# A change to a kernel

A Trainium2 kernel in Tile for eight cores. Each change is traced through the code before it is run; then its result is given, and at the end why.

## The inputs

From the reference program:

~~~python
kernel_name = 'mk_macaron_d1_jaxref_r8_cf4d0b'
~~~

The reference program's inputs, by name, type and shape, before any split over the cores:

~~~text
L0_attn_x: bfloat16 [32, 256, 128]
L0_attn_Wq: bfloat16 [128, 256]
L0_attn_Wk: bfloat16 [128, 256]
L0_attn_Wv: bfloat16 [128, 128]
L0_attn_Wo: bfloat16 [128, 128]
L0_ffn_W1: bfloat16 [128, 512]
L0_ffn_b1: bfloat16 [512]
L0_ffn_A1: bfloat16 [3, 128, 8]
L0_ffn_B1: bfloat16 [3, 8, 512]
L0_ffn_R1: bfloat16 [128, 3]
L0_ffn_W2: bfloat16 [512, 128]
L0_ffn_b2: bfloat16 [128]
L0_ffn_A2: bfloat16 [3, 512, 8]
L0_ffn_B2: bfloat16 [3, 8, 128]
L0_ffn_R2: bfloat16 [512, 3]
~~~

## The kernel

This version passes the check below.

~~~python
from contextlib import ExitStack
import concourse.bass as bass
from concourse import mybir
from concourse.libnrt import (
    PhysicalAddress,
    get_dma_mask_from_physical,
    logical_to_physical_core_id,
)
ACT = mybir.ActivationFunctionType
ALU = mybir.AluOpType
AX = mybir.AxisListType
F32 = mybir.dt.float32
BF16 = mybir.dt.bfloat16
NB = 4
EPS_LN = 1e-5
EPS_Z = 1e-12
def input_shard_spec():
    return {"L0_attn_x": (("core_a", "core_b", "hbm"), None, None)}
def kernel(tc, ins, outs):
    nc = tc.nc
    out = outs[0]
    x_in = ins["L0_attn_x"]
    with ExitStack() as st:
        cst = st.enter_context(tc.tile_pool(name="cst", bufs=1))
        act = st.enter_context(tc.tile_pool(name="act", bufs=1))
        wrk = st.enter_context(tc.tile_pool(name="wrk", bufs=2))
        apool = st.enter_context(tc.tile_pool(name="apool", bufs=6))
        psS = st.enter_context(tc.tile_pool(name="psS", bufs=2, space=bass.MemoryType.PSUM))
        psN = st.enter_context(tc.tile_pool(name="psN", bufs=1, space=bass.MemoryType.PSUM))
        psM = st.enter_context(tc.tile_pool(name="psM", bufs=3, space=bass.MemoryType.PSUM))
        def mm_tile(dt=F32):
            return psM.tile([128, 512], dt, name="mm", tag="mm")
        nc.scalar.preload_act_table_set("natural_log_exp_and_others")
        idn = cst.tile([128, 128], BF16, name="idn")
        nc.gpsimd.memset(idn[:], 1.0)
        nc.gpsimd.affine_select(idn[:], idn[:], pattern=[[1, 128]], compare_op=ALU.is_equal, fill=0.0, base=0, channel_multiplier=-1)
        epsl = cst.tile([128, 1], F32, name="epsl")
        nc.vector.memset(epsl[:], EPS_LN)
        b1p = cst.tile([128, 4, 512], BF16, name="b1p")
        nc.vector.memset(b1p[:], 0.0)
        b2p = cst.tile([128, 4, 128], BF16, name="b2p")
        nc.vector.memset(b2p[:], 0.0)
        zgs = cst.tile([128, 2, 8, 4, 32], BF16, name="zgs")
        nc.vector.memset(zgs[:, :, :, :, 24:32], 0.0)
        nc.vector.memset(zgs[:, :, :, :, 24:25], 1.0)
        xb = [cst.tile([128, 2, 128], BF16, name=f"xb{b}") for b in range(NB)]
        ra1 = cst.tile([128, 27], BF16, name="ra1")
        w1 = cst.tile([128, 512], BF16, name="w1")
        nc.sync.dma_start(out=xb[0][:], in_=x_in[0].rearrange("(p j) d -> p j d", j=2))
        nc.scalar.dma_start(out=ra1[:, 0:3], in_=ins["L0_ffn_R1"][:, :])
        nc.scalar.dma_start(
            out=ra1[:, 3:27].rearrange("d (e r) -> d e r", e=3),
            in_=ins["L0_ffn_A1"][:, :, :].rearrange("e d r -> d e r"),
        )
        nc.sync.dma_start(out=xb[1][:], in_=x_in[1].rearrange("(p j) d -> p j d", j=2))
        nc.scalar.dma_start(out=w1[:], in_=ins["L0_ffn_W1"][:, :])
        for j in range(2):
            nc.sync.dma_start(out=b1p[32 * j : 32 * j + 24, j, :], in_=ins["L0_ffn_B1"][:, :, :].rearrange("e r h -> (e r) h"))
            nc.sync.dma_start(out=b1p[32 * j + 24 : 32 * j + 25, j, :], in_=ins["L0_ffn_b1"][:].rearrange("(o h) -> o h", o=1))
        for b in range(2, NB):
            nc.sync.dma_start(out=xb[b][:], in_=x_in[b].rearrange("(p j) d -> p j d", j=2))
        ra2 = cst.tile([128, 4, 27], BF16, name="ra2")
        nc.scalar.dma_start(out=ra2[:, :, 0:3], in_=ins["L0_ffn_R2"][:, :].rearrange("(c p) e -> p c e", p=128))
        for e in range(3):
            nc.scalar.dma_start(
                out=ra2[:, :, 3 + 8 * e : 11 + 8 * e],
                in_=ins["L0_ffn_A2"][e].rearrange("(c p) r -> p c r", p=128),
            )
        w2 = cst.tile([128, 4, 128], BF16, name="w2")
        nc.scalar.dma_start(out=w2[:], in_=ins["L0_ffn_W2"][:, :].rearrange("(c p) d -> p c d", p=128))
        for j in range(4):
            nc.sync.dma_start(out=b2p[32 * j : 32 * j + 24, j, :], in_=ins["L0_ffn_B2"][:, :, :].rearrange("e r h -> (e r) h"))
            nc.sync.dma_start(out=b2p[32 * j + 24 : 32 * j + 25, j, :], in_=ins["L0_ffn_b2"][:].rearrange("(o h) -> o h", o=1))
        wq = cst.tile([128, 256], BF16, name="wq")
        wk = cst.tile([128, 256], BF16, name="wk")
        wv = cst.tile([128, 128], BF16, name="wv")
        wo = cst.tile([128, 128], BF16, name="wo")
        for t, n in ((wq, "Wq"), (wk, "Wk"), (wv, "Wv"), (wo, "Wo")):
            nc.sync.dma_start(out=t[:], in_=ins["L0_attn_" + n][:, :])
        for j in range(2, 4):
            nc.sync.dma_start(out=b1p[32 * j : 32 * j + 24, j, :], in_=ins["L0_ffn_B1"][:, :, :].rearrange("e r h -> (e r) h"))
            nc.sync.dma_start(out=b1p[32 * j + 24 : 32 * j + 25, j, :], in_=ins["L0_ffn_b1"][:].rearrange("(o h) -> o h", o=1))
        wqm = cst.tile([128, 2, 2, 128], BF16, name="wqm")
        nc.gpsimd.memset(wqm[:], 0.0)
        tri = cst.tile([128, 256], BF16, name="tri")
        nc.gpsimd.memset(tri[:], 1.0)
        nc.gpsimd.affine_select(tri[:], tri[:], pattern=[[1, 256]], compare_op=ALU.is_ge, fill=0.0, base=0, channel_multiplier=-1)
        ones = cst.tile([128, 128], BF16, name="ones")
        nc.gpsimd.memset(ones[:], 1.0)
        onesp = cst.tile([128, 4, 32], BF16, name="onesp")
        nc.gpsimd.memset(onesp[:], 0.0)
        for i in range(4):
            nc.gpsimd.memset(onesp[:, i, 8 * i : 8 * i + 8], 1.0)
        epsr = cst.tile([128, 128], BF16, name="epsr")
        nc.gpsimd.memset(epsr[:], 2.0 * EPS_Z / 128.0)
        selr = cst.tile([128, 512], BF16, name="selr")
        nc.gpsimd.memset(selr[:, 0:256], 0.0)
        nc.gpsimd.memset(selr[:, 256:512], 1.0)
        wqv = wq[:].rearrange("d (f r t c) -> d f r t c", f=2, r=4, t=2)
        for par in range(2):
            for hf in range(2):
                nc.gpsimd.tensor_copy(
                    wqm[:, hf, par, :].rearrange("d (r t c) -> d r t c", r=4, t=2)[:, :, par, :],
                    wqv[:, hf, :, par, :],
                )
        vpad = [cst.tile([128, 2, 16, 32], BF16, name=f"vpad{b}") for b in range(NB)]
        for b in range(NB):
            nc.gpsimd.memset(vpad[b][:], 0.0)
        def layernorm_T(src, T, name, dst=None):
            stt = wrk.tile([128, T, 6], F32, name="stt", tag=f"stt{T}")
            mv = wrk.tile([128, T, 2], F32, name="mv", tag=f"mv{T}")
            rs = wrk.tile([128, T], F32, name="rs", tag=f"rs{T}")
            xn = wrk.tile([128, T, 128], BF16, name="xn", tag=f"xn{T}")
            for t in range(T):
                nc.vector.bn_stats(stt[:, t, :], src(t))
            for t in range(T):
                nc.vector.bn_aggr(mv[:, t, :], stt[:, t, :])
            nc.scalar.activation(rs[:], mv[:, :, 1], ACT.Ln, bias=epsl[:], scale=1.0)
            nc.scalar.activation(rs[:], rs[:], ACT.Exp, scale=-0.5)
            for t in range(T):
                nc.vector.tensor_scalar(xn[:, t, :], src(t), mv[:, t, 0:1], rs[:, t : t + 1], ALU.subtract, ALU.mult)
            tp = mm_tile(BF16)
            for t in range(T):
                nc.tensor.transpose(tp[:, 128 * t : 128 * t + 128], xn[:, t, :], idn[:])
            return tp
        def gates(g, T, slot):
            mx = wrk.tile([128, T], F32, name="mx", tag=f"mx{T}")
            ee = wrk.tile([128, T, 3], F32, name="ee", tag=f"ee{T}")
            nc.vector.reduce_max(mx[:], g[:, :, 0:3], axis=AX.X)
            nc.vector.tensor_tensor(ee[:], g[:, :, 0:3], mx[:].unsqueeze(2).to_broadcast([128, T, 3]), ALU.subtract)
            nc.scalar.activation(ee[:], ee[:], ACT.Exp)
            sm = wrk.tile([128, T], F32, name="sm", tag=f"sm{T}")
            nc.vector.reduce_sum(sm[:], ee[:], axis=AX.X)
            rc = wrk.tile([128, T], F32, name="rc", tag=f"rc{T}")
            nc.vector.reciprocal(rc[:], sm[:])
            nc.vector.scalar_tensor_tensor(ee[:], ee[:], 0.125, rc[:].unsqueeze(2).to_broadcast([128, T, 3]), ALU.mult, ALU.mult)
            zg = zgs[:, slot % 2, slot // 2, 0:T, :]
            nc.vector.tensor_tensor(
                zg[:, :, 0:24].rearrange("p t (e r) -> p t e r", e=3),
                g[:, :, 3:27].rearrange("p t (e r) -> p t e r", e=3),
                ee[:].unsqueeze(3).to_broadcast([128, T, 3, 8]),
                ALU.mult,
            )
            tp = mm_tile(BF16)
            nc.tensor.transpose(tp[0 : 32 * T, 0:128], zg, idn[:])
            zt = wrk.tile([128, 128], BF16, name="zt", tag="zt")
            nc.vector.tensor_copy(zt[0 : 32 * T, :], tp[0 : 32 * T, 0:128])
            return zt
        def ffn(src, T, idx, emit):
            N = T * 128
            tp = layernorm_T(src, T, f"f{idx}")
            xnT = wrk.tile([128, N], BF16, name="xnT", tag=f"xnT{N}")
            nc.vector.tensor_copy(xnT[:], tp[:, 0:N])
            gp = mm_tile()
            g = gp[:].rearrange("p (t c) -> p t c", c=32)
            for t in range(T):
                nc.tensor.matmul(g[:, t, 0:27], lhsT=xnT[:, 128 * t : 128 * t + 128], rhs=ra1[:], start=True, stop=True)
            zt = gates(g[:, 0:T, :], T, 2 * idx)
            h = wrk.tile([128, 4, N], BF16, name="h", tag=f"h{N}")
            for c in range(4):
                hp = mm_tile()
                nc.tensor.matmul(hp[:, 0:N], lhsT=w1[:, 128 * c : 128 * c + 128], rhs=xnT[:], start=True, stop=False, skip_group_check=True)
                for t in range(T):
                    nc.tensor.matmul(
                        hp[:, 128 * t : 128 * t + 128],
                        lhsT=b1p[0 : 32 * T, t, 128 * c : 128 * c + 128],
                        rhs=zt[0 : 32 * T, :],
                        start=False,
                        stop=t == T - 1,
                        skip_group_check=True,
                    )
                nc.scalar.activation(h[:, c, :], hp[:, 0:N], ACT.Relu)
            gp = mm_tile()
            g = gp[:].rearrange("p (t c) -> p t c", c=32)
            for t in range(T):
                for c in range(4):
                    nc.tensor.matmul(g[:, t, 0:27], lhsT=h[:, c, 128 * t : 128 * t + 128], rhs=ra2[:, c, :], start=c == 0, stop=c == 3)
            zt = gates(g[:, 0:T, :], T, 2 * idx + 1)
            op = mm_tile()
            o = op[:].rearrange("p (t c) -> p t c", c=128)
            for t in range(T):
                for c in range(4):
                    nc.tensor.matmul(o[:, t, :], lhsT=h[:, c, 128 * t : 128 * t + 128], rhs=w2[:, c, :], start=c == 0, stop=False)
                nc.tensor.matmul(o[:, t, :], lhsT=zt[0 : 32 * T, :], rhs=b2p[0 : 32 * T, t, :], start=False, stop=True)
            emit(o)
        def attn(b, src, emit):
            tp = layernorm_T(src, 2, f"a{b}")
            xT = wrk.tile([128, 256], BF16, name="xT", tag="xT")
            nc.vector.tensor_copy(
                xT[:].rearrange("d (p j) -> d j p", j=2), tp[:, 0:256].rearrange("d (j p) -> d j p", j=2)
            )
            qT = wrk.tile([128, 2, 2, 256], BF16, name="qT", tag="qT")
            kT = wrk.tile([128, 2, 256], BF16, name="kT", tag="kT")
            kp = mm_tile()
            for hf in range(2):
                nc.tensor.matmul(kp[:, 256 * hf : 256 * hf + 256], lhsT=wk[:, 128 * hf : 128 * hf + 128], rhs=xT[:], start=True, stop=True)
            nc.vector.tensor_copy(kT[:].rearrange("p a b -> p (a b)"), kp[:])
            for par in range(2):
                qp = mm_tile()
                for hf in range(2):
                    nc.tensor.matmul(qp[:, 256 * hf : 256 * hf + 256], lhsT=wqm[:, hf, par, :], rhs=xT[:], start=True, stop=True)
                nc.vector.tensor_copy(qT[:, par].rearrange("p a b -> p (a b)"), qp[:])
            vp = mm_tile()
            for kb in range(2):
                nc.tensor.matmul(vp[:, 128 * kb : 128 * kb + 128], lhsT=xT[:, 128 * kb : 128 * kb + 128], rhs=wv[:], start=True, stop=True)
            vn = wrk.tile([128, 2, 128], BF16, name="vn", tag="vn")
            nc.vector.tensor_copy(vn[:].rearrange("p a b -> p (a b)"), vp[:, 0:256])
            vpd = vpad[b]
            vflat = vpd[:].rearrange("p k h c -> p (k h c)")
            dst = bass.AP(vflat.tensor, vflat.offset, [list(vflat.ap[0]), [128, 8], [40, 4], [1, 8]])
            nc.gpsimd.tensor_copy(dst, vn[:].rearrange("p k (g i e) -> p (k g) i e", g=4, i=4))
            nd = psN.tile([128, 512], F32, name="nd", tag="nd")
            def acc(o, lhsT, rhs, start=False, stop=False):
                nc.tensor.matmul(o, lhsT=lhsT, rhs=rhs, start=start, stop=stop, skip_group_check=True)
            acc(nd[:], epsr[:], selr[:], start=True)
            acc(nd[:, 0:256], vn[:, 0, :], tri[:])
            acc(nd[:, 128:256], vn[:, 1, :], tri[:, 0:128])
            acc(nd[:, 256:512], ones[:], tri[:])
            acc(nd[:, 384:512], ones[:], tri[:, 0:128])
            units = []
            for par in range(2):
                for ra, rb in ((0, 1), (2, 3), (1, 0), (3, 2)):
                    units.append(((0, ra, par), (1, rb, par)))
            prev = []
            def flush(last=False):
                seq = []
                for A, heads in prev:
                    for s, (hf, rg, par) in enumerate(heads):
                        seq.append((A, s, 8 * hf + 2 * rg + par))
                for kb, c0, c1, q0 in ((0, 0, 256, 0), (1, 256, 384, 128)):
                    for A, s, hd in seq:
                        g, i = hd // 4, hd % 4
                        acc(nd[32 * g : 32 * g + 32, q0:256], vpd[:, kb, hd, :], A[:, s, c0:c1])
                    for A, s, hd in seq:
                        g, i = hd // 4, hd % 4
                        acc(nd[32 * g : 32 * g + 32, 256 + q0 : 512], onesp[:, i, :], A[:, s, c0:c1], stop=last and kb == 1)
                prev.clear()
            for u, heads in enumerate(units):
                S = psS.tile([128, 2, 512], F32, name="S", tag="S")
                for kb, c0, c1, q0 in ((0, 0, 256, 0), (1, 256, 384, 128)):
                    for s, (hf, rg, par) in enumerate(heads):
                        nc.tensor.matmul(
                            S[:, s, c0:c1],
                            lhsT=kT[32 * rg : 32 * rg + 32, hf, 128 * kb : 128 * kb + 128],
                            rhs=qT[32 * rg : 32 * rg + 32, par, hf, q0:256],
                            start=kb == 0,
                            stop=kb == 1,
                            skip_group_check=True,
                        )
                A = apool.tile([128, 2, 384], BF16, name="A", tag="A")
                nc.scalar.activation(A[:], S[:, :, 0:384], ACT.Square, scale=0.25, bias=1.0)
                dg = A[:].rearrange("p s (a c) -> p s a c", a=3)[:, :, 0:3:2, :]
                nc.gpsimd.affine_select(dg, dg, pattern=[[0, 2], [0, 2], [1, 128]], compare_op=ALU.is_ge, fill=0.0, base=0, channel_multiplier=-1)
                prev.append((A, heads))
                if len(prev) == 2:
                    flush(u == len(units) - 1)
            rc = wrk.tile([128, 256], F32, name="rden", tag="rden")
            nc.scalar.activation(rc[:], nd[:, 256:512], ACT.Ln)
            nc.scalar.activation(rc[:], rc[:], ACT.Exp, scale=-1.0)
            yT = wrk.tile([128, 256], BF16, name="yT", tag="yT")
            nc.vector.tensor_tensor(yT[:], nd[:, 0:256], rc[:], ALU.mult)
            op = mm_tile()
            yv = yT[:].rearrange("f (p j) -> f j p", j=2)
            for j in range(2):
                nc.tensor.matmul(op[:, 128 * j : 128 * j + 128], lhsT=yv[:, j, :], rhs=wo[:], start=True, stop=True)
            emit(op[:, 0:256].rearrange("p (t c) -> p t c", c=128))
        x1 = [act.tile([128, 2, 128], F32, name=f"x1_{b}") for b in range(NB)]
        x2 = [act.tile([128, 2, 128], F32, name=f"x2_{b}") for b in range(NB)]
        xo = [act.tile([128, 2, 128], BF16, name=f"xo_{b}") for b in range(NB)]
        recv = act.tile([128, NB, 8, 2, 128], BF16, name="recv")
        outv = out.rearrange("(r b) (p j) d -> p r b j d", r=8, j=2)
        def ffn_group(idx, bs, src, res, dst):
            def emit(o):
                for k, b in enumerate(bs):
                    nc.vector.scalar_tensor_tensor(dst[b][:], o[:, 2 * k : 2 * k + 2, :], 0.5, res[b][:], ALU.mult, ALU.add)
            ffn(lambda t: src[bs[t // 2]][:, t % 2, :], 2 * len(bs), idx, emit)
        def attn_b(b):
            def emit(o):
                nc.vector.tensor_tensor(x2[b][:], o, x1[b][:], ALU.add)
            attn(b, lambda t: x1[b][:, t, :], emit)
        with tc.collective(replica_groups=[list(range(8))], shared_outs=[recv[:]], sems=NB) as cc:
            def ship(b):
                for arm in tc.SwitchCoreId([mybir.EngineType.Pool, mybir.EngineType.SP], n=128):
                    rank = arm.logical % 8
                    p0 = logical_to_physical_core_id(arm.logical - rank, 0)
                    dst = PhysicalAddress.from_phys(p0)
                    if rank == 0:
                        if b == 0:
                            cc.wait_entry_barrier(synchronizes=[recv[:]])
                        inc = 0
                        for r in range(1, 8):
                            src = logical_to_physical_core_id(arm.logical + r, 0)
                            inc += bin(get_dma_mask_from_physical(src, p0)).count("1")
                        cc.wait_inc(cc.sems[b], inc, acquire=[recv[:, b]])
                        nc.sync.dma_start(out=outv[:, 0, b], in_=xo[b][:])
                        nc.sync.dma_start(out=outv[:, 1:8, b], in_=recv[:, b, 1:8])
                    else:
                        cc.remote_dma(
                            recv[:, b, rank],
                            xo[b][:],
                            remote_sem=cc.sems[b],
                            pid=dst.pnc,
                            routing_id=dst.rid,
                            dma_engine_mask=get_dma_mask_from_physical(int(arm), p0),
                        )
            ffn_group(0, [0], xb, xb, x1)
            ffn_group(1, [1], xb, xb, x1)
            attn_b(0)
            ffn_group(2, [2, 3], xb, xb, x1)
            attn_b(1)
            attn_b(2)
            ffn_group(3, [0, 1], x2, x2, xo)
            ship(0)
            ship(1)
            attn_b(3)
            ffn_group(4, [2], x2, x2, xo)
            ship(2)
            ffn_group(5, [3], x2, x2, xo)
            ship(3)
~~~

## The check

Each version is built for the chip and then run in the instruction-level simulator with its race detector on. The run must end, and the outputs must be finite and agree with the reference within bounds. A version can fail by a data race, a semaphore race, a deadlock, NaN or inf, wrong values, a read of memory that it has not written, or a refusal by the build. The simulator fills memory that was never written with NaN and refuses most reads of bytes that still belong to an earlier tile. Tile gives a tile its slot at its first write; tiles of one tag take their slots in the order in which the code first writes them, while other ready work may be reordered; a deadlock over slots is found when the kernel is built.

## Change 1, to the kernel above

~~~diff
--- before.py
+++ after.py
@@ -16,6 +16,19 @@
 EPS_Z = 1e-12
 def input_shard_spec():
     return {"L0_attn_x": (("core_a", "core_b", "hbm"), None, None)}
+def interleave(*streams):
+    live = [[g, n, 0] for g, n in streams]
+    while live:
+        live.sort(key=lambda s: (s[2] + 0.5) / s[1])
+        s = live[0]
+        try:
+            next(s[0])
+            s[2] += 1
+        except StopIteration:
+            live.remove(s)
+def chain(*gens):
+    for g in gens:
+        yield from g
 def kernel(tc, ins, outs):
     nc = tc.nc
     out = outs[0]
@@ -23,261 +36,268 @@
     with ExitStack() as st:
         cst = st.enter_context(tc.tile_pool(name="cst", bufs=1))
         act = st.enter_context(tc.tile_pool(name="act", bufs=1))
-        wrk = st.enter_context(tc.tile_pool(name="wrk", bufs=2))
-        apool = st.enter_context(tc.tile_pool(name="apool", bufs=6))
+        wrk = st.enter_context(tc.tile_pool(name="wrk", bufs=3))
+        apool = st.enter_context(tc.tile_pool(name="apool", bufs=8))
         psS = st.enter_context(tc.tile_pool(name="psS", bufs=2, space=bass.MemoryType.PSUM))
-        psN = st.enter_context(tc.tile_pool(name="psN", bufs=1, space=bass.MemoryType.PSUM))
-        psM = st.enter_context(tc.tile_pool(name="psM", bufs=3, space=bass.MemoryType.PSUM))
-        def mm_tile(dt=F32):
-            return psM.tile([128, 512], dt, name="mm", tag="mm")
+        psF = st.enter_context(tc.tile_pool(name="psF", bufs=2, space=bass.MemoryType.PSUM))
+        psA = st.enter_context(tc.tile_pool(name="psA", bufs=1, space=bass.MemoryType.PSUM))
+        psY = st.enter_context(tc.tile_pool(name="psY", bufs=1, space=bass.MemoryType.PSUM))
+        def from_S(dt=F32):
+            return psS.tile([128, 1024], dt, name="S", tag="S")
+        def from_F(dt=F32):
+            return psF.tile([128, 512], dt, name="fm", tag="fm")
+        def from_A(dt=F32):
+            return psA.tile([128, 512], dt, name="am", tag="am")
         nc.scalar.preload_act_table_set("natural_log_exp_and_others")
         idn = cst.tile([128, 128], BF16, name="idn")
         nc.gpsimd.memset(idn[:], 1.0)
         nc.gpsimd.affine_select(idn[:], idn[:], pattern=[[1, 128]], compare_op=ALU.is_equal, fill=0.0, base=0, channel_multiplier=-1)
         epsl = cst.tile([128, 1], F32, name="epsl")
         nc.vector.memset(epsl[:], EPS_LN)
-        b1p = cst.tile([128, 4, 512], BF16, name="b1p")
-        nc.vector.memset(b1p[:], 0.0)
-        b2p = cst.tile([128, 4, 128], BF16, name="b2p")
-        nc.vector.memset(b2p[:], 0.0)
-        zgs = cst.tile([128, 2, 8, 4, 32], BF16, name="zgs")
-        nc.vector.memset(zgs[:, :, :, :, 24:32], 0.0)
-        nc.vector.memset(zgs[:, :, :, :, 24:25], 1.0)
+        b1z = cst.tile([128, 512], BF16, name="b1z")
+        nc.vector.memset(b1z[:], 0.0)
+        b2z = cst.tile([128, 128], BF16, name="b2z")
+        nc.vector.memset(b2z[:], 0.0)
+        NZ = 6
+        zgs = cst.tile([128, NZ, 2, 32], BF16, name="zgs")
+        nc.vector.memset(zgs[:, :, :, 24:32], 0.0)
+        nc.vector.memset(zgs[:, :, :, 24:25], 1.0)
         xb = [cst.tile([128, 2, 128], BF16, name=f"xb{b}") for b in range(NB)]
+        def load_x(b):
+            nc.sync.dma_start(out=xb[b][:], in_=x_in[b].rearrange("(p j) d -> p j d", j=2))
         ra1 = cst.tile([128, 27], BF16, name="ra1")
         w1 = cst.tile([128, 512], BF16, name="w1")
-        nc.sync.dma_start(out=xb[0][:], in_=x_in[0].rearrange("(p j) d -> p j d", j=2))
+        ra2 = cst.tile([128, 4, 27], BF16, name="ra2")
+        w2 = cst.tile([128, 4, 128], BF16, name="w2")
+        wq = cst.tile([128, 256], BF16, name="wq")
+        wk = cst.tile([128, 256], BF16, name="wk")
+        wv = cst.tile([128, 128], BF16, name="wv")
+        wo = cst.tile([128, 128], BF16, name="wo")
+        load_x(0)
         nc.scalar.dma_start(out=ra1[:, 0:3], in_=ins["L0_ffn_R1"][:, :])
         nc.scalar.dma_start(
             out=ra1[:, 3:27].rearrange("d (e r) -> d e r", e=3),
             in_=ins["L0_ffn_A1"][:, :, :].rearrange("e d r -> d e r"),
         )
-        nc.sync.dma_start(out=xb[1][:], in_=x_in[1].rearrange("(p j) d -> p j d", j=2))
+        load_x(1)
         nc.scalar.dma_start(out=w1[:], in_=ins["L0_ffn_W1"][:, :])
-        for j in range(2):
-            nc.sync.dma_start(out=b1p[32 * j : 32 * j + 24, j, :], in_=ins["L0_ffn_B1"][:, :, :].rearrange("e r h -> (e r) h"))
-            nc.sync.dma_start(out=b1p[32 * j + 24 : 32 * j + 25, j, :], in_=ins["L0_ffn_b1"][:].rearrange("(o h) -> o h", o=1))
-        for b in range(2, NB):
-            nc.sync.dma_start(out=xb[b][:], in_=x_in[b].rearrange("(p j) d -> p j d", j=2))
-        ra2 = cst.tile([128, 4, 27], BF16, name="ra2")
+        nc.sync.dma_start(out=b1z[0:24, :], in_=ins["L0_ffn_B1"][:, :, :].rearrange("e r h -> (e r) h"))
+        nc.sync.dma_start(out=b1z[24:25, :], in_=ins["L0_ffn_b1"][:].rearrange("(o h) -> o h", o=1))
         nc.scalar.dma_start(out=ra2[:, :, 0:3], in_=ins["L0_ffn_R2"][:, :].rearrange("(c p) e -> p c e", p=128))
         for e in range(3):
-            nc.scalar.dma_start(
+            nc.sync.dma_start(
                 out=ra2[:, :, 3 + 8 * e : 11 + 8 * e],
                 in_=ins["L0_ffn_A2"][e].rearrange("(c p) r -> p c r", p=128),
             )
-        w2 = cst.tile([128, 4, 128], BF16, name="w2")
         nc.scalar.dma_start(out=w2[:], in_=ins["L0_ffn_W2"][:, :].rearrange("(c p) d -> p c d", p=128))
-        for j in range(4):
-            nc.sync.dma_start(out=b2p[32 * j : 32 * j + 24, j, :], in_=ins["L0_ffn_B2"][:, :, :].rearrange("e r h -> (e r) h"))
-            nc.sync.dma_start(out=b2p[32 * j + 24 : 32 * j + 25, j, :], in_=ins["L0_ffn_b2"][:].rearrange("(o h) -> o h", o=1))
-        wq = cst.tile([128, 256], BF16, name="wq")
-        wk = cst.tile([128, 256], BF16, name="wk")
-        wv = cst.tile([128, 128], BF16, name="wv")
-        wo = cst.tile([128, 128], BF16, name="wo")
-        for t, n in ((wq, "Wq"), (wk, "Wk"), (wv, "Wv"), (wo, "Wo")):
+        nc.sync.dma_start(out=b2z[0:24, :], in_=ins["L0_ffn_B2"][:, :, :].rearrange("e r h -> (e r) h"))
+        nc.sync.dma_start(out=b2z[24:25, :], in_=ins["L0_ffn_b2"][:].rearrange("(o h) -> o h", o=1))
+        for t, n in ((wk, "Wk"), (wq, "Wq"), (wv, "Wv"), (wo, "Wo")):
             nc.sync.dma_start(out=t[:], in_=ins["L0_attn_" + n][:, :])
-        for j in range(2, 4):
-            nc.sync.dma_start(out=b1p[32 * j : 32 * j + 24, j, :], in_=ins["L0_ffn_B1"][:, :, :].rearrange("e r h -> (e r) h"))
-            nc.sync.dma_start(out=b1p[32 * j + 24 : 32 * j + 25, j, :], in_=ins["L0_ffn_b1"][:].rearrange("(o h) -> o h", o=1))
-        wqm = cst.tile([128, 2, 2, 128], BF16, name="wqm")
-        nc.gpsimd.memset(wqm[:], 0.0)
+        load_x(2)
+        load_x(3)
+        qz = [cst.tile([128, 2, 8, 256], BF16, name=f"qz{k}") for k in range(2)]
+        nc.gpsimd.memset(qz[0][:], 0.0)
         tri = cst.tile([128, 256], BF16, name="tri")
         nc.gpsimd.memset(tri[:], 1.0)
         nc.gpsimd.affine_select(tri[:], tri[:], pattern=[[1, 256]], compare_op=ALU.is_ge, fill=0.0, base=0, channel_multiplier=-1)
-        ones = cst.tile([128, 128], BF16, name="ones")
-        nc.gpsimd.memset(ones[:], 1.0)
-        onesp = cst.tile([128, 4, 32], BF16, name="onesp")
-        nc.gpsimd.memset(onesp[:], 0.0)
-        for i in range(4):
-            nc.gpsimd.memset(onesp[:, i, 8 * i : 8 * i + 8], 1.0)
-        epsr = cst.tile([128, 128], BF16, name="epsr")
-        nc.gpsimd.memset(epsr[:], 2.0 * EPS_Z / 128.0)
-        selr = cst.tile([128, 512], BF16, name="selr")
-        nc.gpsimd.memset(selr[:, 0:256], 0.0)
-        nc.gpsimd.memset(selr[:, 256:512], 1.0)
-        wqv = wq[:].rearrange("d (f r t c) -> d f r t c", f=2, r=4, t=2)
-        for par in range(2):
-            for hf in range(2):
-                nc.gpsimd.tensor_copy(
-                    wqm[:, hf, par, :].rearrange("d (r t c) -> d r t c", r=4, t=2)[:, :, par, :],
-                    wqv[:, hf, :, par, :],
-                )
-        vpad = [cst.tile([128, 2, 16, 32], BF16, name=f"vpad{b}") for b in range(NB)]
-        for b in range(NB):
-            nc.gpsimd.memset(vpad[b][:], 0.0)
-        def layernorm_T(src, T, name, dst=None):
-            stt = wrk.tile([128, T, 6], F32, name="stt", tag=f"stt{T}")
-            mv = wrk.tile([128, T, 2], F32, name="mv", tag=f"mv{T}")
-            rs = wrk.tile([128, T], F32, name="rs", tag=f"rs{T}")
-            xn = wrk.tile([128, T, 128], BF16, name="xn", tag=f"xn{T}")
-            for t in range(T):
+        vaug = [cst.tile([128, 2, 16, 9], BF16, name=f"vaug{k}") for k in range(2)]
+        for k in range(2):
+            nc.gpsimd.memset(vaug[k][:], 1.0)
+        nc.gpsimd.memset(qz[1][:], 0.0)
+        def layernorm_T(src, ps):
+            stt = wrk.tile([128, 2, 6], F32, name="stt")
+            mv = wrk.tile([128, 2, 2], F32, name="mv")
+            rs = wrk.tile([128, 2], F32, name="rs")
+            xn = wrk.tile([128, 2, 128], BF16, name="xn")
+            for t in range(2):
                 nc.vector.bn_stats(stt[:, t, :], src(t))
-            for t in range(T):
+            for t in range(2):
                 nc.vector.bn_aggr(mv[:, t, :], stt[:, t, :])
             nc.scalar.activation(rs[:], mv[:, :, 1], ACT.Ln, bias=epsl[:], scale=1.0)
             nc.scalar.activation(rs[:], rs[:], ACT.Exp, scale=-0.5)
-            for t in range(T):
+            for t in range(2):
                 nc.vector.tensor_scalar(xn[:, t, :], src(t), mv[:, t, 0:1], rs[:, t : t + 1], ALU.subtract, ALU.mult)
-            tp = mm_tile(BF16)
-            for t in range(T):
+            tp = ps(BF16)
+            for t in range(2):
                 nc.tensor.transpose(tp[:, 128 * t : 128 * t + 128], xn[:, t, :], idn[:])
             return tp
-        def gates(g, T, slot):
-            mx = wrk.tile([128, T], F32, name="mx", tag=f"mx{T}")
-            ee = wrk.tile([128, T, 3], F32, name="ee", tag=f"ee{T}")
+        zslot = [0]
+        def gates(g, ps):
+            mx = wrk.tile([128, 2], F32, name="mx")
+            ee = wrk.tile([128, 2, 3], F32, name="ee")
+            sm = wrk.tile([128, 2], F32, name="sm")
+            rc = wrk.tile([128, 2], F32, name="rc")
             nc.vector.reduce_max(mx[:], g[:, :, 0:3], axis=AX.X)
-            nc.vector.tensor_tensor(ee[:], g[:, :, 0:3], mx[:].unsqueeze(2).to_broadcast([128, T, 3]), ALU.subtract)
+            nc.vector.tensor_tensor(ee[:], g[:, :, 0:3], mx[:].unsqueeze(2).to_broadcast([128, 2, 3]), ALU.subtract)
             nc.scalar.activation(ee[:], ee[:], ACT.Exp)
-            sm = wrk.tile([128, T], F32, name="sm", tag=f"sm{T}")
+            yield
             nc.vector.reduce_sum(sm[:], ee[:], axis=AX.X)
-            rc = wrk.tile([128, T], F32, name="rc", tag=f"rc{T}")
             nc.vector.reciprocal(rc[:], sm[:])
-            nc.vector.scalar_tensor_tensor(ee[:], ee[:], 0.125, rc[:].unsqueeze(2).to_broadcast([128, T, 3]), ALU.mult, ALU.mult)
-            zg = zgs[:, slot % 2, slot // 2, 0:T, :]
+            nc.vector.scalar_tensor_tensor(ee[:], ee[:], 0.125, rc[:].unsqueeze(2).to_broadcast([128, 2, 3]), ALU.mult, ALU.mult)
+            zg = zgs[:, zslot[0] % NZ]
+            zslot[0] += 1
             nc.vector.tensor_tensor(
                 zg[:, :, 0:24].rearrange("p t (e r) -> p t e r", e=3),
                 g[:, :, 3:27].rearrange("p t (e r) -> p t e r", e=3),
-                ee[:].unsqueeze(3).to_broadcast([128, T, 3, 8]),
+                ee[:].unsqueeze(3).to_broadcast([128, 2, 3, 8]),
                 ALU.mult,
             )
-            tp = mm_tile(BF16)
-            nc.tensor.transpose(tp[0 : 32 * T, 0:128], zg, idn[:])
-            zt = wrk.tile([128, 128], BF16, name="zt", tag="zt")
-            nc.vector.tensor_copy(zt[0 : 32 * T, :], tp[0 : 32 * T, 0:128])
+            yield
+            tp = ps(BF16)
+            for t in range(2):
+                rep = zg[:, t, :].unsqueeze(1).to_broadcast([128, 4, 32])
+                nc.tensor.transpose(tp[:, 128 * t : 128 * t + 128], rep, idn[:])
+            zt = wrk.tile([128, 256], BF16, name="zt")
+            nc.vector.tensor_copy(zt[:], tp[:, 0:256])
+            yield
             return zt
-        def ffn(src, T, idx, emit):
-            N = T * 128
-            tp = layernorm_T(src, T, f"f{idx}")
-            xnT = wrk.tile([128, N], BF16, name="xnT", tag=f"xnT{N}")
-            nc.vector.tensor_copy(xnT[:], tp[:, 0:N])
-            gp = mm_tile()
-            g = gp[:].rearrange("p (t c) -> p t c", c=32)
-            for t in range(T):
-                nc.tensor.matmul(g[:, t, 0:27], lhsT=xnT[:, 128 * t : 128 * t + 128], rhs=ra1[:], start=True, stop=True)
-            zt = gates(g[:, 0:T, :], T, 2 * idx)
-            h = wrk.tile([128, 4, N], BF16, name="h", tag=f"h{N}")
-            for c in range(4):
-                hp = mm_tile()
-                nc.tensor.matmul(hp[:, 0:N], lhsT=w1[:, 128 * c : 128 * c + 128], rhs=xnT[:], start=True, stop=False, skip_group_check=True)
-                for t in range(T):
-                    nc.tensor.matmul(
-                        hp[:, 128 * t : 128 * t + 128],
-                        lhsT=b1p[0 : 32 * T, t, 128 * c : 128 * c + 128],
-                        rhs=zt[0 : 32 * T, :],
-                        start=False,
-                        stop=t == T - 1,
-                        skip_group_check=True,
-                    )
-                nc.scalar.activation(h[:, c, :], hp[:, 0:N], ACT.Relu)
-            gp = mm_tile()
-            g = gp[:].rearrange("p (t c) -> p t c", c=32)
-            for t in range(T):
+        def mm(o, lhsT, rhs, start, stop):
+            nc.tensor.matmul(o, lhsT=lhsT, rhs=rhs, start=start, stop=stop, skip_group_check=True)
+        FFN_STEPS = 12
+        def ffn(src, res, dst, ps):
+            tp = layernorm_T(lambda t: src[:, t, :], ps)
+            yield
+            xnT = wrk.tile([128, 256], BF16, name="xnT")
+            nc.vector.tensor_copy(xnT[:], tp[:, 0:256])
+            gp = ps()
+            g = gp[:, 0:64].rearrange("p (t c) -> p t c", c=32)
+            for t in range(2):
+                mm(g[:, t, 0:27], xnT[:, 128 * t : 128 * t + 128], ra1[:], True, True)
+            yield
+            zt = yield from gates(g, ps)
+            h = wrk.tile([128, 4, 256], BF16, name="h")
+            for c2 in range(2):
+                hp = ps()
+                for k in range(2):
+                    c = 2 * c2 + k
+                    o = hp[:, 256 * k : 256 * k + 256]
+                    mm(o, w1[:, 128 * c : 128 * c + 128], xnT[:], k == 0, False)
+                for k in range(2):
+                    c = 2 * c2 + k
+                    o = hp[:, 256 * k : 256 * k + 256]
+                    mm(o, b1z[:, 128 * c : 128 * c + 128], zt[:], False, k == 1)
+                nc.scalar.activation(h[:, 2 * c2 : 2 * c2 + 2, :].rearrange("p a b -> p (a b)"), hp[:, 0:512], ACT.Relu)
+                yield
+            gp = ps()
+            g = gp[:, 0:64].rearrange("p (t c) -> p t c", c=32)
+            for t in range(2):
                 for c in range(4):
-                    nc.tensor.matmul(g[:, t, 0:27], lhsT=h[:, c, 128 * t : 128 * t + 128], rhs=ra2[:, c, :], start=c == 0, stop=c == 3)
-            zt = gates(g[:, 0:T, :], T, 2 * idx + 1)
-            op = mm_tile()
-            o = op[:].rearrange("p (t c) -> p t c", c=128)
-            for t in range(T):
+                    mm(g[:, t, 0:27], h[:, c, 128 * t : 128 * t + 128], ra2[:, c, :], c == 0, c == 3)
+            yield
+            zt = yield from gates(g, ps)
+            op = ps()
+            o = op[:, 0:256].rearrange("p (t c) -> p t c", c=128)
+            for t in range(2):
                 for c in range(4):
-                    nc.tensor.matmul(o[:, t, :], lhsT=h[:, c, 128 * t : 128 * t + 128], rhs=w2[:, c, :], start=c == 0, stop=False)
-                nc.tensor.matmul(o[:, t, :], lhsT=zt[0 : 32 * T, :], rhs=b2p[0 : 32 * T, t, :], start=False, stop=True)
-            emit(o)
-        def attn(b, src, emit):
-            tp = layernorm_T(src, 2, f"a{b}")
-            xT = wrk.tile([128, 256], BF16, name="xT", tag="xT")
+                    mm(o[:, t, :], h[:, c, 128 * t : 128 * t + 128], w2[:, c, :], c == 0, False)
+                mm(o[:, t, :], zt[:, 128 * t : 128 * t + 128], b2z[:], False, True)
+            yield
+            nc.vector.scalar_tensor_tensor(dst[:], o, 0.5, res[:], ALU.mult, ALU.add)
+            yield
+        xTs, kTs = {}, {}
+        APRE_STEPS = 4
+        def apre(b, src, ps):
+            tp = layernorm_T(lambda t: src[:, t, :], ps)
+            yield
+            xT = wrk.tile([128, 256], BF16, name="xT")
             nc.vector.tensor_copy(
                 xT[:].rearrange("d (p j) -> d j p", j=2), tp[:, 0:256].rearrange("d (j p) -> d j p", j=2)
             )
-            qT = wrk.tile([128, 2, 2, 256], BF16, name="qT", tag="qT")
-            kT = wrk.tile([128, 2, 256], BF16, name="kT", tag="kT")
-            kp = mm_tile()
+            qp = ps()
             for hf in range(2):
-                nc.tensor.matmul(kp[:, 256 * hf : 256 * hf + 256], lhsT=wk[:, 128 * hf : 128 * hf + 128], rhs=xT[:], start=True, stop=True)
-            nc.vector.tensor_copy(kT[:].rearrange("p a b -> p (a b)"), kp[:])
-            for par in range(2):
-                qp = mm_tile()
-                for hf in range(2):
-                    nc.tensor.matmul(qp[:, 256 * hf : 256 * hf + 256], lhsT=wqm[:, hf, par, :], rhs=xT[:], start=True, stop=True)
-                nc.vector.tensor_copy(qT[:, par].rearrange("p a b -> p (a b)"), qp[:])
-            vp = mm_tile()
+                mm(qp[:, 256 * hf : 256 * hf + 256], wq[:, 128 * hf : 128 * hf + 128], xT[:], True, True)
+            qT = wrk.tile([128, 2, 256], BF16, name="qT")
+            nc.vector.tensor_copy(qT[:].rearrange("p a b -> p (a b)"), qp[:, 0:512])
+            z = qz[b % 2]
+            for h in range(8):
+                nc.sync.dma_start(out=z[16 * h : 16 * h + 16, :, h, :], in_=qT[16 * h : 16 * h + 16, :, :])
+            yield
+            kp = ps()
+            for hf in range(2):
+                mm(kp[:, 256 * hf : 256 * hf + 256], wk[:, 128 * hf : 128 * hf + 128], xT[:], True, True)
+            kT = wrk.tile([128, 2, 256], BF16, name="kT")
+            nc.scalar.copy(kT[:].rearrange("p a b -> p (a b)"), kp[:, 0:512])
+            kTs[b] = kT
+            yield
+            vp = ps()
             for kb in range(2):
-                nc.tensor.matmul(vp[:, 128 * kb : 128 * kb + 128], lhsT=xT[:, 128 * kb : 128 * kb + 128], rhs=wv[:], start=True, stop=True)
-            vn = wrk.tile([128, 2, 128], BF16, name="vn", tag="vn")
-            nc.vector.tensor_copy(vn[:].rearrange("p a b -> p (a b)"), vp[:, 0:256])
-            vpd = vpad[b]
-            vflat = vpd[:].rearrange("p k h c -> p (k h c)")
-            dst = bass.AP(vflat.tensor, vflat.offset, [list(vflat.ap[0]), [128, 8], [40, 4], [1, 8]])
-            nc.gpsimd.tensor_copy(dst, vn[:].rearrange("p k (g i e) -> p (k g) i e", g=4, i=4))
-            nd = psN.tile([128, 512], F32, name="nd", tag="nd")
-            def acc(o, lhsT, rhs, start=False, stop=False):
-                nc.tensor.matmul(o, lhsT=lhsT, rhs=rhs, start=start, stop=stop, skip_group_check=True)
-            acc(nd[:], epsr[:], selr[:], start=True)
-            acc(nd[:, 0:256], vn[:, 0, :], tri[:])
-            acc(nd[:, 128:256], vn[:, 1, :], tri[:, 0:128])
-            acc(nd[:, 256:512], ones[:], tri[:])
-            acc(nd[:, 384:512], ones[:], tri[:, 0:128])
-            units = []
-            for par in range(2):
-                for ra, rb in ((0, 1), (2, 3), (1, 0), (3, 2)):
-                    units.append(((0, ra, par), (1, rb, par)))
-            prev = []
-            def flush(last=False):
-                seq = []
-                for A, heads in prev:
-                    for s, (hf, rg, par) in enumerate(heads):
-                        seq.append((A, s, 8 * hf + 2 * rg + par))
-                for kb, c0, c1, q0 in ((0, 0, 256, 0), (1, 256, 384, 128)):
-                    for A, s, hd in seq:
-                        g, i = hd // 4, hd % 4
-                        acc(nd[32 * g : 32 * g + 32, q0:256], vpd[:, kb, hd, :], A[:, s, c0:c1])
-                    for A, s, hd in seq:
-                        g, i = hd // 4, hd % 4
-                        acc(nd[32 * g : 32 * g + 32, 256 + q0 : 512], onesp[:, i, :], A[:, s, c0:c1], stop=last and kb == 1)
-                prev.clear()
-            for u, heads in enumerate(units):
-                S = psS.tile([128, 2, 512], F32, name="S", tag="S")
-                for kb, c0, c1, q0 in ((0, 0, 256, 0), (1, 256, 384, 128)):
-                    for s, (hf, rg, par) in enumerate(heads):
-                        nc.tensor.matmul(
-                            S[:, s, c0:c1],
-                            lhsT=kT[32 * rg : 32 * rg + 32, hf, 128 * kb : 128 * kb + 128],
-                            rhs=qT[32 * rg : 32 * rg + 32, par, hf, q0:256],
-                            start=kb == 0,
-                            stop=kb == 1,
-                            skip_group_check=True,
-                        )
-                A = apool.tile([128, 2, 384], BF16, name="A", tag="A")
-                nc.scalar.activation(A[:], S[:, :, 0:384], ACT.Square, scale=0.25, bias=1.0)
-                dg = A[:].rearrange("p s (a c) -> p s a c", a=3)[:, :, 0:3:2, :]
-                nc.gpsimd.affine_select(dg, dg, pattern=[[0, 2], [0, 2], [1, 128]], compare_op=ALU.is_ge, fill=0.0, base=0, channel_multiplier=-1)
-                prev.append((A, heads))
-                if len(prev) == 2:
-                    flush(u == len(units) - 1)
-            rc = wrk.tile([128, 256], F32, name="rden", tag="rden")
-            nc.scalar.activation(rc[:], nd[:, 256:512], ACT.Ln)
-            nc.scalar.activation(rc[:], rc[:], ACT.Exp, scale=-1.0)
-            yT = wrk.tile([128, 256], BF16, name="yT", tag="yT")
-            nc.vector.tensor_tensor(yT[:], nd[:, 0:256], rc[:], ALU.mult)
-            op = mm_tile()
+                mm(vp[:, 128 * kb : 128 * kb + 128], xT[:, 128 * kb : 128 * kb + 128], wv[:], True, True)
+            nc.vector.tensor_copy(
+                vaug[b % 2][:, :, :, 0:8].rearrange("p k h e -> p (k h) e"),
+                vp[:, 0:256].rearrange("p (kh e) -> p kh e", e=8),
+            )
+            yield
+        AMAIN_STEPS = 10
+        def amain(b, x1b, x2b):
+            kT, z, va = kTs[b], qz[b % 2], vaug[b % 2]
+            vf = va[:].rearrange("p k h e -> p k (h e)")
+            yp = psY.tile([128, 512], F32, name="yp", tag="yp")
+            y = yp[:, 0:288].rearrange("p (t c) -> p t c", c=144)
+            mm(y[:, 0, :], tri[:, 0:128], vf[:, 0, :], True, False)
+            mm(y[:, 1, :], tri[:, 128:256], vf[:, 0, :], False, False)
+            mm(y[:, 1, :], tri[:, 0:128], vf[:, 1, :], False, False)
+            pend = []
+            def av(last):
+                kind, hf, h0, A = pend.pop(0)
+                for i in range(4 if kind == 0 else 8):
+                    hd = 8 * hf + h0 + i
+                    o = [y[:, t, 9 * hd : 9 * hd + 9] for t in range(2)]
+                    if kind == 0:
+                        for t in range(2):
+                            mm(o[t], A[:, 256 * i + 128 * t : 256 * i + 128 * t + 128], va[:, 0, hd, :], False, False)
+                    else:
+                        mm(o[1], A[:, 128 * i : 128 * i + 128], va[:, 1, hd, :], False, last and i == 7)
+            for kind, hf, h0 in ((0, 0, 0), (0, 0, 4), (1, 0, 0), (0, 1, 0), (0, 1, 4), (1, 1, 0)):
+                S = from_S()
+                for s in range(2):
+                    if kind == 0:
+                        mm(S[:, 512 * s : 512 * s + 512], kT[:, hf, 0:128], z[:, hf, h0 + 2 * s : h0 + 2 * s + 2, :], True, True)
+                    else:
+                        mm(S[:, 512 * s : 512 * s + 512], kT[:, hf, 128:256], z[:, hf, 4 * s : 4 * s + 4, 128:256], True, True)
+                A = apool.tile([128, 1024], BF16, name="A")
+                nc.scalar.activation(A[:], S[:], ACT.Square, scale=0.25, bias=1.0)
+                n = 4 if kind == 0 else 8
+                dg = A[:].rearrange("p (h c) -> p h c", h=n)[:, :, 0:128]
+                nc.gpsimd.affine_select(dg, dg, pattern=[[0, n], [1, 128]], compare_op=ALU.is_ge, fill=0.0, base=0, channel_multiplier=-1)
+                pend.append((kind, hf, h0, A))
+                yield
+                if len(pend) > 2:
+                    av(False)
+            while pend:
+                av(len(pend) == 1)
+            yield
+            y4 = y.rearrange("p t (h e) -> p t h e", e=9)
+            rd = wrk.tile([128, 2, 16], F32, name="rd")
+            nc.vector.tensor_scalar(rd[:], y4[:, :, :, 8], 2.0 * EPS_Z, None, ALU.add)
+            nc.vector.reciprocal(rd[:], rd[:])
+            yn = wrk.tile([128, 2, 128], BF16, name="yn")
+            nc.vector.tensor_tensor(
+                yn[:].rearrange("p t (h e) -> p (t h) e", e=8),
+                yp[:, 0:288].rearrange("p (th e) -> p th e", e=9)[:, :, 0:8],
+                rd[:].rearrange("p t h -> p (t h)").unsqueeze(2).to_broadcast([128, 32, 8]),
+                ALU.mult,
+            )
+            yield
+            tp = from_A(BF16)
+            for t in range(2):
+                nc.tensor.transpose(tp[:, 128 * t : 128 * t + 128], yn[:, t, :], idn[:])
+            yT = wrk.tile([128, 256], BF16, name="yT")
+            nc.scalar.copy(yT[:], tp[:, 0:256])
+            yield
+            op = from_A()
             yv = yT[:].rearrange("f (p j) -> f j p", j=2)
             for j in range(2):
-                nc.tensor.matmul(op[:, 128 * j : 128 * j + 128], lhsT=yv[:, j, :], rhs=wo[:], start=True, stop=True)
-            emit(op[:, 0:256].rearrange("p (t c) -> p t c", c=128))
+                mm(op[:, 128 * j : 128 * j + 128], yv[:, j, :], wo[:], True, True)
+            nc.vector.tensor_tensor(
+                x2b[:].rearrange("p t c -> p (t c)"), op[:, 0:256], x1b[:].rearrange("p t c -> p (t c)"), ALU.add
+            )
+            yield
         x1 = [act.tile([128, 2, 128], F32, name=f"x1_{b}") for b in range(NB)]
         x2 = [act.tile([128, 2, 128], F32, name=f"x2_{b}") for b in range(NB)]
         xo = [act.tile([128, 2, 128], BF16, name=f"xo_{b}") for b in range(NB)]
         recv = act.tile([128, NB, 8, 2, 128], BF16, name="recv")
         outv = out.rearrange("(r b) (p j) d -> p r b j d", r=8, j=2)
-        def ffn_group(idx, bs, src, res, dst):
-            def emit(o):
-                for k, b in enumerate(bs):
-                    nc.vector.scalar_tensor_tensor(dst[b][:], o[:, 2 * k : 2 * k + 2, :], 0.5, res[b][:], ALU.mult, ALU.add)
-            ffn(lambda t: src[bs[t // 2]][:, t % 2, :], 2 * len(bs), idx, emit)
-        def attn_b(b):
-            def emit(o):
-                nc.vector.tensor_tensor(x2[b][:], o, x1[b][:], ALU.add)
-            attn(b, lambda t: x1[b][:, t, :], emit)
         with tc.collective(replica_groups=[list(range(8))], shared_outs=[recv[:]], sems=NB) as cc:
             def ship(b):
                 for arm in tc.SwitchCoreId([mybir.EngineType.Pool, mybir.EngineType.SP], n=128):
@@ -303,17 +323,22 @@
                             routing_id=dst.rid,
                             dma_engine_mask=get_dma_mask_from_physical(int(arm), p0),
                         )
-            ffn_group(0, [0], xb, xb, x1)
-            ffn_group(1, [1], xb, xb, x1)
-            attn_b(0)
-            ffn_group(2, [2, 3], xb, xb, x1)
-            attn_b(1)
-            attn_b(2)
-            ffn_group(3, [0, 1], x2, x2, xo)
+            def f1(b, ps):
+                return (ffn(xb[b], xb[b], x1[b], ps), FFN_STEPS)
+            def f2(b, ps):
+                return (ffn(x2[b], x2[b], xo[b], ps), FFN_STEPS)
+            def ap(b, ps):
+                return (apre(b, x1[b], ps), APRE_STEPS)
+            def am(b):
+                return (amain(b, x1[b], x2[b]), AMAIN_STEPS)
+            interleave(f1(0, from_F), f1(1, from_S))
+            interleave(ap(0, from_A))
+            interleave(am(0), f1(2, from_F), ap(1, from_A))
+            interleave(am(1), f1(3, from_F), ap(2, from_A))
+            interleave(am(2), f2(0, from_F), ap(3, from_A))
+            interleave(am(3), f2(1, from_F))
             ship(0)
             ship(1)
-            attn_b(3)
-            ffn_group(4, [2], x2, x2, xo)
+            interleave(f2(2, from_F), f2(3, from_S))
             ship(2)
-            ffn_group(5, [3], x2, x2, xo)
             ship(3)
~~~

### Trace

1. The diff, in order.
- Helpers `interleave` and `chain` are added; they step Python generators and emit nothing themselves.
- Pools: `wrk` goes 2→3, `apool` 6→8. `psM`/`psN` become `psF` (2), `psA` (1) and `psY` (1).
- Constants: single-copy `b1z`/`b2z`, `zgs` of six slots, two `qz`, two `vaug`. `wqm`, `vpad`, `ones`, `onesp`, `epsr` and `selr` go. Load order changes.
- `layernorm_T`, `gates` and `ffn` become two-tile generators; the gate transpose reads a broadcast.
- Attention splits into `apre` (Q by DMA into `qz`) and `amain` (token-major accumulator `yp`).
- The driver becomes `interleave` phases; the body of `ship` is unchanged.

2. PSUM space. `from_S` F32 is 1024×4 = 4096 B, two banks, times 2 = 4. `psF` takes 2, `psA` 1, `psY` 1. The total is 8 of 8 banks. The BF16 requests under the same tags are smaller and fit. SBUF growth is small: `qz` is 2×8192 B and `A` is 8×2048 B per partition, far from 208 KiB.

3. Bias rows. `b1z` is zeroed over 128 rows, then rows 0–23 and 24 are loaded. `rep` is [128,4,32] with step 0 in the middle, so the transpose output is 128 rows by 128 columns, four copies of the 32 gate columns. Does every column hold written data? Columns 0:24 come from the multiply, 24:32 from the memsets. With K=128, copies 1–3 meet zero rows of `b1z`, so only one copy counts. Token column 128t+p matches `xnT`'s. The step-0 dimension is an element step along the partition; dim 0 still steps one row, as the Trainium skill's SBUF page demands.

4. `zgs` slots. `zslot[0]` is read and advanced in one uninterrupted segment, and `zg` stays a local across the later yields, so two streams take different slots. Eight FFNs take 16 slots modulo 6; use 6 rewrites slot 0 after use 0's transpose, and Tile orders that write after read by its access history.

5. Accumulation in `hp`. `k == 0` starts and clears the 2 KiB bank's bits, writing columns 0:256; `k=1` with start False finds clear bits in 256:512 and overwrites. Then `b1z` adds to both halves. Could the k=1 matmul precede the start? Tile keeps queue order between two TensorE accesses in one bank, and the Trainium skill's PSUM page says matmuls complete in issue order. In `o`, `t=1`, `c=0` clears bits only after `t=0` has received its `b2z` term; the same bank order closes that case.

6. Q. Head 8·hf+h has columns 128·hf+16h of `Wq`, since the removed view was f, r, t, c with c=16. So `qT[16h:16h+16]` is head h, placed at `z[16h:16h+16, :, h, :]`. All other rows of that h are zero from the memset on GpSimd. Trip h=0 covers partitions 0–15, h=3 48–63, h=7 112–127. DMA has no 32-partition start rule in the Trainium skill. K=128 against `kT[:, hf]` leaves only head h's sixteen terms.

7. Is `qz[b % 2]` overwritten while read? `ap(1)` runs with `am(0)`: slot 1 against slot 0. `ap(2)` runs with `am(1)` and rewrites slot 0; `am(0)`'s readers precede it in code, so the DMA carries a tracked wait. `vaug` follows the same parity. `kT` has three slots with two live.

8. Scores. Unit (0,0,0): s=0 takes heads 0–1 with 256 queries each, s=1 heads 2–3; each is 512 columns in its own bank. Unit (1,0,0): s=0 takes heads 0–3 with queries 128–255, s=1 heads 4–7. The last unit (1,1,0) is the same for hf=1. The mask: n=4 covers the first 128 of 256 per head, n=8 all 128 per head; both are diagonal blocks, keeping q ≥ k. Indices 256i+128t and 128i in `av` match.

9. `yp`. The first matmul clears the bank and writes 0:144; `y[:, 1, :]` overwrites 144:288 on clear bits, then adds key block 1. Each `av` adds nine columns at 144t+9hd; for hd=15, t=1 this ends at 288. Column 8 of each head is the ones column of `vaug`: the memset writes all, the copy writes only 0:8. Thus the denominator is Σ(A+1), with 2·EPS_Z added on DVE. Is a partial sum read? The readers follow every matmul in code on the same tile. `y[:, 0]` never gets stop=True, but `last_mm` has no effect by the PSUM page.

10. `pend`: after the third unit the length is 3 and the oldest drains; after unit 6 the length returns to 2, and the `while` drains both, the last with kind 1, `last` True. At most three `A` are live in eight slots.

11. Token order. `xT` column 2p+j takes `tp` column 128j+p. `y` rows are tokens 128t+q; the transpose restores token-order columns, and `yv` picks 2p+j again, matching `x1`. The views merge: k stride 144 = 16×9, and (t h e) is 288 contiguous.

12. Can `psA` with one slot lock? `apre`'s `tp` is held over a yield, and `amain` allocates in segments 8 and 9 (keys 0.85, 0.95), `apre` at 0.125, 0.375, 0.625 and 0.875. Each tile's reader (`xT`, `qT`, `kT`, `vaug`, `yT`, `x2b`) needs only its own earlier tiles, never a later `am` tile. So each release comes before the next claim. `psF` serves one stream per phase; `from_S` serves `f1(1)` before `am(0)`, and `f2(3)` after `am(3)`. `psY`'s next user waits for the `yn` multiply, which needs nothing later.

13. Operand legality. GpSimd touches only SBUF. DMAs touch SBUF only. DVE multiplications have one PSUM input: `yn` uses `yp` with SBUF `rd`; `x2b` uses `op` with `x1`. ACT reads S across two adjacent banks, contiguous in one tile. `tensor_scalar(..., None, ALU.add)` passes no second operator; its signature is not printed, so nothing is concluded from it.

14. `ship`. `ship(0)` and `ship(1)` follow `f2(0)` and `f2(1)`, which write `xo`; each `cc.sems[b]` is used once by all senders to rank 0. The SP queue now also carries Q DMAs, all earlier in code and not dependent on `ship`.

15. Weighing. No fault has been found. The riskiest access is the DMA write into the reused `qz[b % 2]` between two attention passes; `z = qz[b % 2]` as one tracked tile, with parity separating neighbours, closes it. Next is the nine-column accumulation in one bank, closed by the single start on the first matmul. Residual risk lies in unprinted builder checks on the step-0 transpose and the omitted operator. The forecast is a pass.

Verdict before the run: it passes the check (chance of passing: 83 in 100).

### Result

The version was refused by the build.

~~~text
AssertionError: matmul: the stationary operand (lhsT) lowers to [[384, 128], [0, 4], [1, 32]], which must be a [K, M] pattern with exactly one free dimension (got 3 dims including the partition dim); slice or rearrange lhsT so its free dims merge (the compiler back end: "RHS AP can only have one free dimension")
~~~

## Trying a fix

The message describes the stationary operand of the gate transpose, `nc.tensor.transpose(tp[:, 128 * t : 128 * t + 128], rep, idn[:])`. One partition row of `zgs` holds 6 × 2 × 32 = 384 elements, hence [384, 128]. The change built `rep = zg[:, t, :].unsqueeze(1).to_broadcast([128, 4, 32])`, which adds [0, 4] before [1, 32]. A step of 0 cannot merge with a run of 32, so two free dimensions remain where one is allowed. A repair must supply 128 stored columns with step 1, since `zt` and `b1z`/`b2z` are used at 128 rows. Widening each slot to 128 columns, zero from 25 on, does this without a copy: rows 25 to 127 of both bias constants are zero already. Every other printed stationary operand has one free dimension.

~~~diff
--- before.py
+++ after.py
@@ -60,6 +60,6 @@
         nc.vector.memset(b2z[:], 0.0)
         NZ = 6
-        zgs = cst.tile([128, NZ, 2, 32], BF16, name="zgs")
-        nc.vector.memset(zgs[:, :, :, 24:32], 0.0)
+        zgs = cst.tile([128, NZ, 2, 128], BF16, name="zgs")
+        nc.vector.memset(zgs[:, :, :, 24:128], 0.0)
         nc.vector.memset(zgs[:, :, :, 24:25], 1.0)
         xb = [cst.tile([128, 2, 128], BF16, name=f"xb{b}") for b in range(NB)]
@@ -147,6 +147,5 @@
             tp = ps(BF16)
             for t in range(2):
-                rep = zg[:, t, :].unsqueeze(1).to_broadcast([128, 4, 32])
-                nc.tensor.transpose(tp[:, 128 * t : 128 * t + 128], rep, idn[:])
+                nc.tensor.transpose(tp[:, 128 * t : 128 * t + 128], zg[:, t, :], idn[:])
             zt = wrk.tile([128, 256], BF16, name="zt")
             nc.vector.tensor_copy(zt[:], tp[:, 0:256])
~~~

`zg[:, t, :]` is one run of 128 written columns, so the transpose has one free dimension and fills all 128 rows of `zt`. The bias product keeps its 25 useful terms, and the rest is zero times zero. `zgs` grows to 3072 B per partition, which fits. The risk lies in code that the build had not reached: the `z` slices with two free dimensions as moving operands against flat outputs, `tensor_scalar` with `None`, and the dense interleaving. Chance of passing: 72 in 100.

The patched version passed the check.

The run confirms that one stored run of 128 columns satisfies the builder and that the rest of the change then passes the check; the patched version was not run on a chip. The patch cures the fault for the check and adds no order. It gives up the fourfold broadcast, whose extra copies met zero bias rows, and takes a wider `zgs`. The two hunks were tested only together. "A repair must supply 128 stored columns with step 1" was too strict. Transposing the 32 stored columns alone and using only the first 32 rows of `zt`, `b1z` and `b2z` would also give a stationary operand with one free dimension; that form was not run. The check asks for no other change.

## Why change 1 failed

The rule that decides the case comes from the message: a stationary operand has one free dimension. Two with counts above 1 merge only when the outer step equals the inner step times the inner count, which a broadcast's step cannot do over a longer run.

In the kernel before the change the operand was `zg` = `zgs[:, slot % 2, slot // 2, 0:T, :]`, whose steps 32 and 1 merge into one run of 32·T.

On a chip. The build refuses this version, so no program exists and nothing reaches a chip.

The trace in hindsight. Step 3 went wrong. It reached the operand, "`rep` is [128,4,32] with step 0 in the middle", and closed it with "dim 0 still steps one row, as the Trainium skill's SBUF page demands". That rule concerns partitions; that a stationary operand may carry two free dimensions was assumed. Writing out the pattern of `rep` from the printed shapes shows two free dimensions that cannot merge, while the kernel's other transposes, such as that of `xn[:, t, :]`, take a single run. The exact limit is stated by the message.

Step 13, on operand legality, visited GpSimd, DMA, DVE and ACT but no TensorE operand. Step 15 did name "unprinted builder checks on the step-0 transpose" as residual risk, yet ranked it behind `qz` and the nine-column accumulation. The patched version changed neither of those two and passed.

Step 1 is false in one detail that does not bear on the refusal: it lists `layernorm_T` among the generators, but that function holds no `yield` and returns `tp` directly. Two details of step 13 are false as written and do not bear on it either: "DMAs touch SBUF only" leaves out the DMAs that read the inputs from HBM and write the output there (none touches PSUM), and `x2b` is written by an addition, not a multiplication.

To carry over. When a change feeds a broadcast or rearranged view to a matmul or transpose as the stationary operand, write its [step, count] list and check that the free dimensions merge into one; a step of 0 over a longer run never does.
